# A change to a kernel

A Trainium2 kernel in raw Bass. Each change is traced through the code before it is run; then its result is given, and at the end why.

## The inputs

The reference program's inputs, by name, type and shape:

~~~text
x: float32 [4, 1024, 512]
ctx_1024: float32 [4, 1024, 512]
L0_xattn_Wq: float32 [512, 512]
L0_xattn_bq: float32 [512]
L0_xattn_Wk: float32 [512, 512]
L0_xattn_bk: float32 [512]
L0_xattn_Wv: float32 [512, 512]
L0_xattn_bv: float32 [512]
L0_xattn_Wo: float32 [512, 512]
L0_xattn_bo: float32 [512]
L0_xattn_gamma: float32 [512]
L0_xattn_beta: float32 [512]
L1_xattn_gamma: float32 [512]
L1_xattn_beta: float32 [512]
~~~

## The kernel

This version passes the check below.

~~~python
from contextlib import ExitStack
import concourse.bass as bass
from concourse import mybir
F32 = mybir.dt.float32
F32R = mybir.dt.float32r
ALU = mybir.AluOpType
ACT = mybir.ActivationFunctionType
AX = mybir.AxisListType
class Stream:
    def __init__(self, engine, sem):
        self.engine, self.sem, self.count, self.seen = engine, sem, 0, {}
    def wait(self, *marks):
        for sem, value in marks:
            if self.seen.get(id(sem), 0) < value:
                self.seen[id(sem)] = value
                self.engine.wait_ge(sem, value)
    def do(self, instruction):
        instruction(self.engine)
    def mark(self, instruction):
        self.count += 1
        instruction(self.engine).then_inc(self.sem, 1)
        return self.sem, self.count
class Landing:
    def __init__(self, sem):
        self.sem, self.count = sem, 0
    def dma(self, stream, start):
        self.count += 16
        stream.do(lambda e: start(e).then_inc(self.sem, 16))
    def mark(self):
        return self.sem, self.count
def build(nc, x, xT, ctx, ctxT, WqT, bq, WkT, bk, WvT, bv, WoT, bo, gamma0, beta0, gamma1, beta1, out):
    B, S, D = x.shape
    P = nc.NUM_PARTITIONS
    DK = 32
    QUAD = P // DK
    G = D // P
    CH = 256
    NC = S // CH
    TPC = CH // P
    KT = S // P
    STEPS = KT
    HALF = 512
    SCALE = float(DK) ** -0.5
    LN_EPS, ATTN_EPS = 1e-5, 1e-6
    LEAD = 3
    LAG = 6
    NQ, NP, NSTAGE = 3, 7, 2
    SPLIT = 3 * DK
    ROWS = SPLIT + 2 * QUAD
    UNITS = NC * G
    with ExitStack() as c:
        def sb(name, shape, dt=F32):
            return c.enter_context(nc.sbuf_tensor(name, shape, dt))
        def ps(name, cols):
            return c.enter_context(nc.psum_tensor(name, [P, cols], F32))
        def sem(name):
            return c.enter_context(nc.semaphore(name))
        wq = sb("wq", [P, G, D])
        wo = sb("wo", [P, G, D])
        k_stack = sb("k_stack", [P, G * QUAD, S], F32R)
        q_stack = sb("q_stack", [P, NQ, QUAD, CH], F32R)
        v_sb = sb("v_sb", [P, KT, D])
        xT_sb = sb("xT_sb", [P, 2, G, CH])
        stage_h = sb("stage_h", [P, NSTAGE, CH], F32R)
        stage_l = sb("stage_l", [P, NSTAGE, CH], F32R)
        outT = sb("outT", [P, 2, G, CH])
        kv_sb = sb("kv_sb", [P, G, D])
        ksum_sb = sb("ksum_sb", [P, D])
        x_nat = sb("x_nat", [P, 2, D])
        y_sb = sb("y_sb", [P, D])
        x1_sb = sb("x1_sb", [P, D])
        e_sb = sb("e_sb", [P, 2, D])
        phi_sb = sb("phi_sb", [P, D])
        phiT_sb = sb("phiT_sb", [P, D])
        rows_sb = {n: sb(n + "_row", [P, D]) for n in ("bv", "bo", "gamma0", "beta0", "gamma1", "beta1")}
        bq_col = sb("bq_col", [P, G])
        bk_col = sb("bk_col", [P, G])
        ident = sb("ident", [P, P])
        ones = sb("ones", [P, P])
        onehot = sb("onehot", [P, QUAD])
        maxes = sb("maxes", [P, 2, 2, TPC, QUAD])
        max_row = sb("max_row", [P, TPC, QUAD])
        neg_max = sb("neg_max", [P, 2, TPC, 2 * QUAD], F32R)
        stats = sb("stats", [P, 6])
        mean_var = sb("mean_var", [P, 2])
        var_eps = sb("var_eps", [P, 1])
        rstd = sb("rstd", [P, 1])
        shift = sb("shift", [P, 1])
        minus_half = sb("minus_half", [P, 1])
        z_sb = sb("z_sb", [P, 3])
        den_inverse = sb("den_inverse", [P, CH // DK])
        with ExitStack() as early:
            def sb_early(name, shape, dt=F32):
                return early.enter_context(nc.sbuf_tensor(name, shape, dt))
            wk = sb_early("wk", [P, G, D])
            wv = sb_early("wv", [P, G, D])
            ctxT_sb = sb_early("ctxT_sb", [P, G, S])
            k_high = sb_early("k_high", [P, HALF], F32R)
            k_low = sb_early("k_low", [P, HALF], F32R)
        p_ring = sb("p_ring", [P, NP, QUAD * CH])
        pair_sum = sb("pair_sum", [P, 2, QUAD * CH])
        quad_sum = sb("quad_sum", [P, QUAD * CH])
        scoreT = [ps(f"scoreT{i}", HALF) for i in range(3)]
        score = [ps(f"score{i}", HALF) for i in range(3)]
        acc = ps("acc", HALF)
        misc = ps("misc", HALF)
        pe, act, dve, pool, sp = (Stream(engine, sem(name)) for engine, name in (
            (nc.tensor, "pe"), (nc.scalar, "act"), (nc.vector, "dve"), (nc.gpsimd, "pool"), (nc.sync, "sp")))
        land = {n: Landing(sem("dma_" + n)) for n in
                ("wq", "wo", "wk0", "wk1", "wk2", "wk3", "wv", "rows", "cols", "xT0", "xT1", "ctxT0", "ctxT1",
                 "x_nat0", "x_nat1", "out0", "out1")}
        free = {}
        def released(name):
            return free.get(name, [])
        cleared = pool.mark(lambda e: e.memset(ident[:], 0.0))
        hot_cleared = pool.mark(lambda e: e.memset(onehot[:], 0.0))
        pool.wait(cleared)
        ident_ready = pool.mark(lambda e: e.affine_select(
            out=ident[:], in_=ident[:], compare_op=ALU.not_equal, fill=1.0, base=0,
            pattern=[[-1, P]], channel_multiplier=1))
        hot = hot_cleared
        for r in range(2):
            pool.wait(hot)
            hot = pool.mark(lambda e, r=r: e.affine_select(
                out=onehot[:], in_=onehot[:], compare_op=ALU.not_equal, fill=1.0,
                base=-(SPLIT + r * QUAD), pattern=[[-1, QUAD]], channel_multiplier=1))
        ones_ready = pool.mark(lambda e: e.memset(ones[:], 1.0))
        half_ready = pool.mark(lambda e: e.memset(minus_half[:], -0.5))
        dve.wait(hot)
        for g in range(G):
            hot_ready = dve.mark(lambda e, g=g: e.tensor_copy(
                k_stack[SPLIT:ROWS, g * QUAD:(g + 1) * QUAD, :],
                onehot[SPLIT:ROWS, :].unsqueeze(2).to_broadcast([2 * QUAD, QUAD, S])))
        for dst, src in ((bq_col, bq), (bk_col, bk)):
            land["cols"].dma(sp, lambda e, d=dst, s=src: e.dma_start(
                d[:], s.rearrange("(t p) -> p t", p=P), allow_slow_non_contiguous=True))
        land_cols = land["cols"].mark()
        land_rows = (land["rows"].sem, 6 * 16)
        def load_rest():
            for name, src in (("bv", bv), ("bo", bo), ("gamma0", gamma0), ("beta0", beta0),
                              ("gamma1", gamma1), ("beta1", beta1)):
                land["rows"].dma(sp, lambda e, n=name, s=src: e.dma_start(
                    rows_sb[n][:], s.partition_broadcast(P)))
            land["wq"].dma(sp, lambda e: e.dma_start(wq[:], WqT.rearrange("(t p) n -> p t n", p=P)))
            land["wo"].dma(sp, lambda e: e.dma_start(wo[:], WoT.rearrange("(t p) n -> p t n", p=P)))
            load_xT(0)
            load_xT(1)
        n_stage = [0]
        stage_land = [Landing(sem(f"dma_stage{i}")) for i in range(NSTAGE + 1)]
        def project_split(weight, bias, src, g, bank, bank_name, high_out, low_out, landed):
            pe.wait(*released(bank_name))
            for t in range(G - 1):
                pe.do(lambda e: e.matmul(bank, weight[:, t, g * P:(g + 1) * P], src[:, t, :],
                                         start=t == 0, stop=False))
                if t % 2:
                    yield
            projected = pe.mark(lambda e: e.matmul(bank, weight[:, G - 1, g * P:(g + 1) * P], src[:, G - 1, :],
                                                   start=False, stop=True))
            act.wait(projected, land_cols, *landed)
            high = act.mark(lambda e: e.activation(high_out, bank, ACT.Identity, bias=bias[:, g:g + 1]))
            dve.wait(projected, high, *landed)
            low = dve.mark(lambda e: e.scalar_tensor_tensor(
                out=low_out, in0=bank, scalar=bias[:, g:g + 1], in1=high_out.bitcast(F32),
                op0=ALU.add, op1=ALU.subtract))
            free[bank_name] = [high, low]
            yield projected, high, low
        def stack(high_src, low_src, high, low, parts, dst, landing):
            sp.wait(high, low)
            for j in range(QUAD):
                for r, part in enumerate(parts):
                    src = high_src if part == "h" else low_src
                    landing.dma(sp, lambda e: e.dma_start(
                        dst(j)[r * DK:(r + 1) * DK, :].bitcast(F32), src[j * DK:(j + 1) * DK, :].bitcast(F32)))
            return landing.mark()
        xT_ready, q_staged, q_ready = {}, {}, {}
        scores2_done = {}
        score1_done = {}
        def load_xT(chunk):
            b, k = divmod(chunk, NC)
            i = chunk % 2
            sp.wait(*released(f"xT{i}"))
            land[f"xT{i}"].dma(sp, lambda e: e.dma_start(
                xT_sb[:, i, :, :], xT[b, :, k * CH:(k + 1) * CH].rearrange("(t p) n -> p t n", p=P)))
            xT_ready[chunk] = land[f"xT{i}"].mark()
        def project_q(unit):
            chunk, g = divmod(unit, G)
            pe.wait(land["wq"].mark(), xT_ready[chunk])
            slot = n_stage[0] % NSTAGE
            n_stage[0] += 1
            for marks in project_split(
                wq, bq_col, xT_sb[:, chunk % 2, :, :], g, misc[:, 0:CH], "misc",
                stage_h[:, slot, :], stage_l[:, slot, :],
                    [stage_land[slot].mark(), stage_land[0].mark()]):
                yield
            projected, high, low = marks
            q_staged[unit] = slot, high, low
            if g == G - 1:
                free[f"xT{chunk % 2}"] = [projected]
                if chunk + 2 < B * NC:
                    load_xT(chunk + 2)
        def stack_q(unit):
            slot, high, low = q_staged[unit]
            i = unit % NQ
            sp.wait(*released(f"q_stack{i}"))
            q_ready[unit] = stack(stage_h[:, slot, :], stage_l[:, slot, :], high, low, "hhl",
                                  lambda j: q_stack[:, i, j, :], stage_land[slot])
        k_ready, v_ready, kv_ready = {}, {}, {}
        spare = [("scoreT0", scoreT[0]), ("scoreT1", scoreT[1]), ("scoreT2", scoreT[2]), ("acc", acc)]
        def keys_and_values(b, fill):
            sp.wait(*released("p_ring"))
            turned = lambda w, g: w[:, g * P:(g + 1) * P].rearrange("(t p) n -> p t n", p=P)
            wk_ready, wv_ready, loaded = [], [], []
            def load_wk(g):
                land[f"wk{g}"].dma(sp, lambda e: e.dma_start(wk[:, :, g * P:(g + 1) * P], turned(WkT, g)))
                wk_ready.append(land[f"wk{g}"].mark())
            def load_ctxT(h):
                cols = slice(h * HALF, (h + 1) * HALF)
                land[f"ctxT{h}"].dma(sp, lambda e: e.dma_start(
                    ctxT_sb[:, :, cols], ctxT[b, :, cols].rearrange("(t p) n -> p t n", p=P)))
                loaded.append(land[f"ctxT{h}"].mark())
            load_wk(0)
            load_ctxT(0)
            load_ctxT(1)
            land["wv"].dma(sp, lambda e: e.dma_start(wv[:], WvT.rearrange("(t p) n -> p t n", p=P)))
            for g in range(1, G):
                load_wk(g)
            if b == 0:
                load_rest()
            n = 0
            for g in range(G):
                for h in range(S // HALF):
                    name, bank = spare[n % len(spare)]
                    n += 1
                    if h == 0:
                        high_out, low_out = (s[:].rearrange("p a n -> p (a n)") for s in (stage_h, stage_l))
                        landing, landed = stage_land[0], [stage_land[0].mark(), stage_land[1].mark()]
                    else:
                        high_out, low_out = k_high[:], k_low[:]
                        landing, landed = stage_land[2], [stage_land[2].mark(), *released("p_ring")]
                    pe.wait(wk_ready[g], loaded[h])
                    *_, (_, high, low) = project_split(wk, bk_col, ctxT_sb[:, :, h * HALF:(h + 1) * HALF], g,
                                                 bank[:], name, high_out, low_out, landed)
                    sp.wait(*released("k_stack"))
                    k_ready[b, g] = k_ready.get((b, g), []) + [
                        stack(high_out, low_out, high, low, "hlh",
                              lambda j: k_stack[:, g * QUAD + j, h * HALF:(h + 1) * HALF], landing)]
                    fill(3)
                for t in range(g * KT // G, (g + 1) * KT // G):
                    name, bank = spare[n % len(spare)]
                    n += 1
                    pe.wait(land["wv"].mark(), *loaded, *released(name))
                    for f in range(G):
                        step = lambda e, f=f: e.matmul(bank[:], ctxT_sb[:, f, t * P:(t + 1) * P],
                                                       wv[:, f, :], start=f == 0, stop=f == G - 1)
                        pe.do(step) if f < G - 1 else None
                    projected = pe.mark(step)
                    dve.wait(projected, land_rows, *released("v_sb"))
                    v_ready[b] = dve.mark(lambda e: e.tensor_tensor(
                        v_sb[:, t, :], bank[:], rows_sb["bv"][:], ALU.add))
                    free[name] = [v_ready[b]]
                    fill(3)
            free["early"] = [projected, *(mark for g in range(G) for mark in k_ready[b, g])]
        def elu(src, src_ready, e_tile, e_name, dst, dst_name):
            act.wait(*src_ready, *released(e_name))
            below = act.mark(lambda e: e.activation(e_tile, src, ACT.Relu, scale=-1.0))
            yield
            act.wait(below)
            grown = act.mark(lambda e: e.activation(e_tile, e_tile, ACT.Exp, scale=-1.0))
            yield
            act.wait(grown)
            less = act.mark(lambda e: e.activation(e_tile, e_tile, ACT.Copy, bias=-1.0))
            yield
            dve.wait(less, *src_ready, *released(dst_name))
            done = dve.mark(lambda e: e.scalar_tensor_tensor(
                out=dst, in0=src, scalar=0.0, in1=e_tile, op0=ALU.max, op1=ALU.add))
            free[e_name] = [done]
            yield done
        def linear_sums(b, fill_pass1):
            banks = [scoreT[0], scoreT[1], scoreT[2], acc]
            phi = [phi_sb[:], phiT_sb[:]]
            names = ["phi", "phiT"]
            for t in range(KT):
                i = t % 2
                sp.wait(*released(f"x_nat{i}"))
                ctx_nat = x_nat[:, i, :]
                land[f"x_nat{i}"].dma(sp, lambda e: e.dma_start(ctx_nat, ctx[b, t * P:(t + 1) * P, :]))
                loaded = land[f"x_nat{i}"].mark()
                *_, done = elu(ctx_nat, [loaded], e_sb[:, i, :], f"e{i}", phi[i], names[i])
                pe.wait(done, loaded, ones_ready, *released("misc"),
                        *released("scoreT0"), *released("scoreT1"), *released("scoreT2"), *released("acc"))
                for d in range(G):
                    pe.do(lambda e, d=d: e.matmul(banks[d][:], phi[i][:, d * P:(d + 1) * P], ctx_nat,
                                                  start=t == 0, stop=t == KT - 1))
                summed = pe.mark(lambda e: e.matmul(misc[:], ones[:], phi[i],
                                                    start=t == 0, stop=t == KT - 1))
                free[names[i]] = [summed]
                free[f"x_nat{i}"] = [summed]
                fill_pass1(t)
            act.wait(summed, *released("kv"))
            dve.wait(summed, *released("kv"))
            kept = [act.mark(lambda e, d=d: e.activation(kv_sb[:, d, :], banks[d][:], ACT.Copy))
                    for d in range(G)]
            sums = dve.mark(lambda e: e.tensor_copy(ksum_sb[:], misc[:]))
            for name, mark in zip(("scoreT0", "scoreT1", "scoreT2", "acc", "misc"), (*kept, sums)):
                free[name] = [mark]
            kv_ready[b] = [kept[3], sums]
            return summed
        n_score = [0]
        shift_ready = {}
        maxed = {}
        def pass1(b, unit, i, h):
            j, t = divmod(i, TPC)
            g = unit % G
            slot = n_score[0] % 3
            n_score[0] += 1
            pe.wait(q_ready[unit], *k_ready[b, g], *released(f"score{slot}"))
            scored = pe.mark(lambda e: e.matmul(
                score[slot][:], q_stack[0:SPLIT, unit % NQ, j, t * P:(t + 1) * P],
                k_stack[0:SPLIT, g * QUAD + j, h * HALF:(h + 1) * HALF], start=True, stop=True))
            dve.wait(scored, *released(f"maxes{unit % 2}"))
            maxed[unit] = dve.mark(lambda e: e.reduce_max(
                maxes[:, unit % 2, h, t, j:j + 1], score[slot][:], AX.X))
            free[f"score{slot}"] = [maxed[unit]]
        def split_max(unit):
            u = unit % 2
            dve.wait(maxed[unit])
            whole = dve.mark(lambda e: e.tensor_tensor(max_row[:], maxes[:, u, 0], maxes[:, u, 1], ALU.max))
            free[f"maxes{u}"] = [whole]
            dve.wait(whole, *released(f"neg_max{u}"))
            high = dve.mark(lambda e: e.tensor_scalar(
                neg_max[:, u, :, 0:QUAD], max_row[:], -1.0, None, ALU.mult))
            dve.wait(high)
            return dve.mark(lambda e: e.scalar_tensor_tensor(
                out=neg_max[:, u, :, QUAD:2 * QUAD], in0=max_row[:], scalar=-1.0,
                in1=neg_max[:, u, :, 0:QUAD].bitcast(F32), op0=ALU.mult, op1=ALU.subtract))
        def place_max(unit, split):
            u, slot = unit % 2, n_score[0] % 3
            n_score[0] += 1
            pe.wait(split, ident_ready, *released(f"score{slot}"))
            for t in range(TPC):
                step = lambda e, t=t: e.matmul(
                    score[slot][SPLIT:ROWS, t * P:(t + 1) * P], neg_max[:, u, t, :].bitcast(F32), ident[:],
                    start=True, stop=True, tile_position=(0, SPLIT))
                pe.do(step) if t < TPC - 1 else None
            turned = pe.mark(step)
            free[f"neg_max{u}"] = [turned]
            act.wait(turned, *released(f"q_stack{unit % NQ}"))
            shift_ready[unit] = act.mark(lambda e: e.activation(
                q_stack[SPLIT:ROWS, unit % NQ, :, :],
                score[slot][SPLIT:ROWS, 0:CH].unsqueeze(1).to_broadcast([2 * QUAD, QUAD, CH]), ACT.Copy))
            free[f"score{slot}"] = [shift_ready[unit]]
        exped = {}
        paired = {}
        quads = {}
        p_free = {}
        def pass2(b, unit, kt, n, h):
            g = unit % G
            i = (2 * n + h) % 3
            pe.wait(shift_ready[unit], hot_ready, *released(f"scoreT{i}"))
            for j in range(2 * h, 2 * h + 2):
                step = lambda e: e.matmul(
                    scoreT[i][:, (j % 2) * CH:(j % 2 + 1) * CH],
                    k_stack[0:ROWS, g * QUAD + j, kt * P:(kt + 1) * P],
                    q_stack[0:ROWS, unit % NQ, j, :], start=True, stop=True)
                pe.do(step) if j % 2 == 0 else None
            scored = pe.mark(step)
            act.wait(scored, *p_free.get(n - NP, released("early")))
            exped[n] = act.mark(lambda e: e.activation(
                p_ring[:, n % NP, h * HALF:(h + 1) * HALF], scoreT[i][:], ACT.Exp, scale=SCALE))
            free[f"scoreT{i}"] = [exped[n]]
            scores2_done[unit] = scored
            free[f"q_stack{unit % NQ}"] = [scored]
        def add_pair(n):
            i = (n // 2) % 2
            pool.wait(exped[n], *released(f"pair{i}"), *released("early"))
            paired[n // 2] = pool.mark(lambda e: e.tensor_tensor(
                pair_sum[:, i, :], p_ring[:, (n - 1) % NP, :], p_ring[:, n % NP, :], ALU.add))
        def add_quad(n, h):
            cols = slice(h * HALF, (h + 1) * HALF)
            dve.wait(paired[n // 2], *released("quad"), *released("early"))
            quads[n // 4] = dve.mark(lambda e: e.tensor_tensor(
                quad_sum[:, cols], pair_sum[:, 0, cols], pair_sum[:, 1, cols], ALU.add))
            free["pair0"] = free["pair1"] = [quads[n // 4]]
        def value_product(b, unit, kt, n):
            pe.wait(exped[n], v_ready[b])
            if kt == 0:
                pe.wait(*released("acc"))
            for j in range(QUAD):
                head = (unit % G) * QUAD + j
                step = lambda e, j=j, head=head: e.matmul(
                    acc[j * DK:(j + 1) * DK, 0:CH], v_sb[:, kt, head * DK:(head + 1) * DK],
                    p_ring[:, n % NP, j * CH:(j + 1) * CH], start=kt == 0, stop=kt == KT - 1,
                    tile_position=(0, j * DK), skip_group_check=True)
                pe.do(step) if j < QUAD - 1 else None
            used = pe.mark(step)
            p_free[n] = [used, paired[n // 2]]
            return used
        def denominator(unit, n, first, last):
            pe.wait(quads[n // 4], ones_ready)
            for j in range(QUAD):
                step = lambda e, j=j: e.matmul(
                    acc[j * DK:(j + 1) * DK, CH:2 * CH], ones[:, 0:DK], quad_sum[:, j * CH:(j + 1) * CH],
                    start=False, stop=last, tile_position=(0, j * DK), skip_group_check=True)
                pe.do(step) if j < QUAD - 1 else None
            summed = pe.mark(step)
            free["quad"] = [summed]
            return summed
        out_done = {}
        def normalise(b, unit, summed):
            chunk, g = b * NC + unit // G % NC, unit % G
            i = chunk % 2
            dve.wait(summed, *released(f"outT{i}"))
            turned = dve.mark(lambda e: e.transpose(outT[:, i, g, :], acc[:, CH:2 * CH]))
            dve.wait(turned)
            inverse = dve.mark(lambda e: e.reciprocal(
                den_inverse[:], outT[:, i, g, :].rearrange("p (a b) -> p a b", b=DK)[:, :, 0]))
            dve.wait(inverse)
            back = dve.mark(lambda e: e.transpose(
                outT[:, i, g, :].rearrange("p (a b) -> p a b", b=DK),
                den_inverse[:].unsqueeze(2).to_broadcast([P, CH // DK, DK])))
            dve.wait(back)
            out_done[chunk] = dve.mark(lambda e: e.tensor_tensor(
                outT[:, i, g, :], acc[:, 0:CH], outT[:, i, g, :], ALU.mult))
            free["acc"] = [out_done[chunk]]
        def layer_norm(src, ready, gamma, beta, scratch, dst, dst_name):
            dve.wait(ready)
            counted = dve.mark(lambda e: e.bn_stats(stats[:], src))
            dve.wait(counted)
            aggregated = dve.mark(lambda e: e.bn_aggr(mean_var[:], stats[:]))
            dve.wait(aggregated)
            added = dve.mark(lambda e: e.tensor_scalar(var_eps[:], mean_var[:, 1:2], LN_EPS, None, ALU.add))
            yield
            pool.wait(added, half_ready)
            root = pool.mark(lambda e: e.tensor_tensor(rstd[:], var_eps[:], minus_half[:], ALU.pow))
            yield
            dve.wait(root)
            offset = dve.mark(lambda e: e.scalar_tensor_tensor(
                out=shift[:], in0=mean_var[:, 0:1], scalar=-1.0, in1=rstd[:], op0=ALU.mult, op1=ALU.mult))
            yield
            act.wait(offset)
            normal = act.mark(lambda e: e.activation(scratch, src, ACT.Identity, scale=rstd[:], bias=shift[:]))
            yield
            dve.wait(normal)
            scaled = dve.mark(lambda e: e.tensor_tensor(scratch, scratch, rows_sb[gamma][:], ALU.mult))
            yield
            pool.wait(scaled, *released(dst_name))
            yield pool.mark(lambda e: e.tensor_tensor(dst, scratch, rows_sb[beta][:], ALU.add))
        n_nat = [0]
        def finish_chunk(chunk):
            b, k = divmod(chunk, NC)
            for t in range(TPC):
                token = k * CH + t * P
                i = n_nat[0] % 2
                n_nat[0] += 1
                sp.wait(*released(f"x_nat{i}"))
                land[f"x_nat{i}"].dma(sp, lambda e: e.dma_start(x_nat[:, i, :], x[b, token:token + P, :]))
                loaded = land[f"x_nat{i}"].mark()
                pool.wait(loaded, land_rows)
                biased = pool.mark(lambda e: e.tensor_tensor(
                    x_nat[:, i, :], x_nat[:, i, :], rows_sb["bo"][:], ALU.add))
                yield
                pe.wait(out_done[chunk], land["wo"].mark(), *released("misc"))
                misc_open[0] = True
                for g in range(G):
                    step = lambda e: e.matmul(misc[:], outT[:, chunk % 2, g, t * P:(t + 1) * P],
                                              wo[:, g, :], start=g == 0, stop=g == G - 1)
                    if g < G - 1:
                        pe.do(step)
                        yield
                projected = pe.mark(step)
                misc_open[0] = False
                free[f"outT{chunk % 2}"] = [projected]
                dve.wait(projected, biased, *released("y"))
                y = dve.mark(lambda e: e.tensor_tensor(y_sb[:], misc[:], x_nat[:, i, :], ALU.add))
                free["misc"] = [y]
                free[f"x_nat{i}"] = [y]
                yield
                x1 = None
                for x1 in layer_norm(y_sb[:], y, "gamma0", "beta0", y_sb[:], x1_sb[:], "x1"):
                    yield
                free["y"] = [x1]
                yield
                for phi in elu(x1_sb[:], [x1], e_sb[:, 0, :], "e0", phi_sb[:], "phi"):
                    yield
                dve.wait(phi, *kv_ready[b])
                dotted = dve.mark(lambda e: e.tensor_tensor_reduce(
                    out=e_sb[:, 1, :], in0=phi_sb[:], in1=ksum_sb[:], scale=1.0, scalar=0.0,
                    op0=ALU.mult, op1=ALU.add, accum_out=z_sb[:, 0:1]))
                dve.wait(dotted)
                shifted = dve.mark(lambda e: e.tensor_scalar(z_sb[:, 1:2], z_sb[:, 0:1], ATTN_EPS, None, ALU.add))
                dve.wait(shifted)
                z = dve.mark(lambda e: e.reciprocal(z_sb[:, 2:3], z_sb[:, 1:2]))
                yield
                pe.wait(phi, ident_ready, *released("misc"))
                for d in range(G):
                    step = lambda e, d=d: e.matmul(
                        misc[:, d * P:(d + 1) * P], phi_sb[:, d * P:(d + 1) * P], ident[:],
                        start=True, stop=True, is_transpose=True)
                    pe.do(step) if d < G - 1 else None
                turned = pe.mark(step)
                free["phi"] = [turned, dotted]
                act.wait(turned, *released("phiT"))
                kept = act.mark(lambda e: e.activation(phiT_sb[:], misc[:], ACT.Copy))
                free["misc"] = [kept]
                yield
                pe.wait(kept, *kv_ready[b], *released("misc"))
                misc_open[0] = True
                for d in range(G):
                    step = lambda e: e.matmul(misc[:], phiT_sb[:, d * P:(d + 1) * P], kv_sb[:, d, :],
                                              start=d == 0, stop=d == G - 1)
                    if d < G - 1:
                        pe.do(step)
                        yield
                attended = pe.mark(step)
                misc_open[0] = False
                free["phiT"] = [attended]
                free["kv"] = [attended, dotted]
                dve.wait(attended, z, x1, *released("y"))
                y = dve.mark(lambda e: e.scalar_tensor_tensor(
                    out=y_sb[:], in0=misc[:], scalar=z_sb[:, 2:3], in1=x1_sb[:], op0=ALU.mult, op1=ALU.add))
                free["misc"] = [y]
                free["x1"] = [y]
                yield
                for result in layer_norm(y_sb[:], y, "gamma1", "beta1", y_sb[:], x_nat[:, i, :], f"x_nat{i}"):
                    yield
                free["y"] = [result]
                sp.wait(result)
                land[f"out{i}"].dma(sp, lambda e: e.dma_start(out[b, token:token + P, :], x_nat[:, i, :]))
                free[f"x_nat{i}"] = [land[f"out{i}"].mark()]
                yield
        background = []
        urgent = []
        misc_open = [False]
        def fill(pieces=1):
            for _ in range(pieces):
                queue = urgent if urgent and not misc_open[0] or not background else background
                if not queue:
                    return
                if next(queue[0], "done") == "done":
                    queue.pop(0)
        def first_queries(unit):
            yield from project_q(unit)
            stack_q(unit)
        for b in range(B):
            if b == 0:
                urgent.extend(first_queries(unit) for unit in range(NQ))
            keys_and_values(b, fill)
            while background or urgent:
                fill()
            first = b * UNITS
            total = UNITS * STEPS
            splits = {}
            def pass1_half(m, h):
                unit = m // STEPS
                if m % STEPS == 0 and h == 0 and 0 < m <= total:
                    place_max(first + unit - 1, splits[unit - 1])
                if m < total:
                    pass1(b, first + unit, m % STEPS, h)
                    if m % STEPS == STEPS - 1 and h == 1:
                        splits[unit] = split_max(first + unit)
            ahead = list(range(2 * (STEPS + LEAD)))
            def pass1_ahead(t):
                for _ in range(3 if t < KT - 1 else len(ahead)):
                    if ahead:
                        pass1_half(*divmod(ahead.pop(0), 2))
            linear_sums(b, pass1_ahead)
            last_value = None
            for n in range(total + LAG + 1):
                unit, kt = first + n // STEPS, n % STEPS
                pass1_half(n + STEPS + LEAD, 0)
                if n < total:
                    pass2(b, unit, kt, n, 0)
                fill()
                quad = n - 3
                if quad % 4 == 3 and 0 <= quad < total:
                    add_quad(quad, 0)
                value = n - LAG
                if 0 <= value < total:
                    last_value = value_product(b, first + value // STEPS, value % STEPS, value)
                pass1_half(n + STEPS + LEAD, 1)
                if n < total:
                    pass2(b, unit, kt, n, 1)
                if quad % 4 == 3 and 0 <= quad < total:
                    add_quad(quad, 1)
                pair = n - 1
                if pair % 2 and 0 < pair < total:
                    add_pair(pair)
                summed = n - 5
                if summed % 4 == 3 and 0 <= summed < total:
                    denominator(first + summed // STEPS, summed, summed % STEPS == 3,
                                summed % STEPS == STEPS - 1)
                if value % STEPS == STEPS - 1 and 0 <= value < total:
                    normalise(b, value // STEPS, last_value)
                    if (value // STEPS) % G == G - 1:
                        background.append(finish_chunk(b * NC + value // STEPS // G))
                fresh = unit + NQ
                if n < total and fresh < B * UNITS:
                    if kt == 2:
                        urgent.append(project_q(fresh))
                    if kt == STEPS - 1:
                        while urgent:
                            fill()
                        stack_q(fresh)
                fill()
            free["k_stack"] = [scores2_done[first + UNITS - 1]]
            free["v_sb"] = [last_value]
            free["p_ring"] = [last_value, quads[total // 4 - 1], paired[total // 2 - 1], *free["quad"]]
            p_free.clear()
        while background:
            fill()
        sp.wait(land["out0"].mark(), land["out1"].mark())
def kernel(x, ctx_1024, L0_xattn_Wq, L0_xattn_bq, L0_xattn_Wk, L0_xattn_bk, L0_xattn_Wv, L0_xattn_bv,
           L0_xattn_Wo, L0_xattn_bo, L0_xattn_gamma, L0_xattn_beta, L1_xattn_gamma, L1_xattn_beta):
    import numpy as np
    import concourse.bacc as bacc
    from concourse.bass_utils import run_bass_kernel_spmd
    def turned(a):
        return np.ascontiguousarray(np.swapaxes(np.asarray(a), -1, -2))
    ins = {
        "x_in": x, "xT_in": turned(x), "ctx_in": ctx_1024, "ctxT_in": turned(ctx_1024),
        "WqT_in": turned(L0_xattn_Wq), "bq_in": L0_xattn_bq, "WkT_in": turned(L0_xattn_Wk), "bk_in": L0_xattn_bk,
        "WvT_in": turned(L0_xattn_Wv), "bv_in": L0_xattn_bv, "WoT_in": turned(L0_xattn_Wo), "bo_in": L0_xattn_bo,
        "gamma0_in": L0_xattn_gamma, "beta0_in": L0_xattn_beta,
        "gamma1_in": L1_xattn_gamma, "beta1_in": L1_xattn_beta,
    }
    nc = bacc.Bacc("TRN2", target_bir_lowering=False, num_devices=1)
    arrays = {n: np.ascontiguousarray(a) for n, a in ins.items()}
    aps = [nc.dram_tensor(n, a.shape, mybir.dt.from_np(a.dtype), kind="ExternalInput").ap() for n, a in arrays.items()]
    res = nc.dram_tensor("res_out", arrays["x_in"].shape, F32, kind="ExternalOutput").ap()
    build(nc, *aps, res)
    return run_bass_kernel_spmd(nc, [arrays], core_ids=[0]).results[0]["res_out"]
~~~

## The check

Each version is built for the chip and then run in the instruction-level simulator with its race detector on. The run must end, and the outputs must be finite and agree with the reference within bounds. A version can fail by a data race, a semaphore race, a deadlock, NaN or inf, wrong values, a read of memory that it has not written, or a refusal by the build. The simulator fills memory that was never written with NaN and refuses most reads of bytes that still belong to an earlier tile.

## Change 1, to the kernel above

~~~diff
--- before.py
+++ after.py
@@ -43,7 +43,7 @@
     SCALE = float(DK) ** -0.5
     LN_EPS, ATTN_EPS = 1e-5, 1e-6
     LEAD = 3
-    LAG = 6
+    LAG = 5
     NQ, NP, NSTAGE = 3, 7, 2
     SPLIT = 3 * DK
     ROWS = SPLIT + 2 * QUAD
@@ -84,6 +84,7 @@
         stats = sb("stats", [P, 6])
         mean_var = sb("mean_var", [P, 2])
         var_eps = sb("var_eps", [P, 1])
+        neg_mean = sb("neg_mean", [P, 1])
         rstd = sb("rstd", [P, 1])
         shift = sb("shift", [P, 1])
         minus_half = sb("minus_half", [P, 1])
@@ -395,7 +396,7 @@
             used = pe.mark(step)
             p_free[n] = [used, paired[n // 2]]
             return used
-        def denominator(unit, n, first, last):
+        def denominator(unit, n, last):
             pe.wait(quads[n // 4], ones_ready)
             for j in range(QUAD):
                 step = lambda e, j=j: e.matmul(
@@ -428,20 +429,20 @@
             dve.wait(counted)
             aggregated = dve.mark(lambda e: e.bn_aggr(mean_var[:], stats[:]))
             dve.wait(aggregated)
+            dve.do(lambda e: e.tensor_scalar(neg_mean[:], mean_var[:, 0:1], -1.0, None, ALU.mult))
             added = dve.mark(lambda e: e.tensor_scalar(var_eps[:], mean_var[:, 1:2], LN_EPS, None, ALU.add))
             yield
             pool.wait(added, half_ready)
             root = pool.mark(lambda e: e.tensor_tensor(rstd[:], var_eps[:], minus_half[:], ALU.pow))
-            yield
-            dve.wait(root)
-            offset = dve.mark(lambda e: e.scalar_tensor_tensor(
-                out=shift[:], in0=mean_var[:, 0:1], scalar=-1.0, in1=rstd[:], op0=ALU.mult, op1=ALU.mult))
+            pool.wait(root)
+            offset = pool.mark(lambda e: e.tensor_tensor(shift[:], neg_mean[:], rstd[:], ALU.mult))
+            yield
             yield
             act.wait(offset)
             normal = act.mark(lambda e: e.activation(scratch, src, ACT.Identity, scale=rstd[:], bias=shift[:]))
             yield
-            dve.wait(normal)
-            scaled = dve.mark(lambda e: e.tensor_tensor(scratch, scratch, rows_sb[gamma][:], ALU.mult))
+            pool.wait(normal)
+            scaled = pool.mark(lambda e: e.tensor_tensor(scratch, scratch, rows_sb[gamma][:], ALU.mult))
             yield
             pool.wait(scaled, *released(dst_name))
             yield pool.mark(lambda e: e.tensor_tensor(dst, scratch, rows_sb[beta][:], ALU.add))
@@ -552,7 +553,7 @@
             splits = {}
             def pass1_half(m, h):
                 unit = m // STEPS
-                if m % STEPS == 0 and h == 0 and 0 < m <= total:
+                if m % STEPS == 1 and h == 0 and 1 < m <= total + 1:
                     place_max(first + unit - 1, splits[unit - 1])
                 if m < total:
                     pass1(b, first + unit, m % STEPS, h)
@@ -565,7 +566,7 @@
                         pass1_half(*divmod(ahead.pop(0), 2))
             linear_sums(b, pass1_ahead)
             last_value = None
-            for n in range(total + LAG + 1):
+            for n in range(total + LAG + 2):
                 unit, kt = first + n // STEPS, n % STEPS
                 pass1_half(n + STEPS + LEAD, 0)
                 if n < total:
@@ -574,9 +575,9 @@
                 quad = n - 3
                 if quad % 4 == 3 and 0 <= quad < total:
                     add_quad(quad, 0)
-                value = n - LAG
-                if 0 <= value < total:
-                    last_value = value_product(b, first + value // STEPS, value % STEPS, value)
+                for value in {0: [], 1: [n - LAG - 1, n - LAG]}.get((n - LAG) % STEPS, [n - LAG]):
+                    if 0 <= value < total:
+                        last_value = value_product(b, first + value // STEPS, value % STEPS, value)
                 pass1_half(n + STEPS + LEAD, 1)
                 if n < total:
                     pass2(b, unit, kt, n, 1)
@@ -585,14 +586,14 @@
                 pair = n - 1
                 if pair % 2 and 0 < pair < total:
                     add_pair(pair)
-                summed = n - 5
+                fill()
+                summed = n - LAG
                 if summed % 4 == 3 and 0 <= summed < total:
-                    denominator(first + summed // STEPS, summed, summed % STEPS == 3,
-                                summed % STEPS == STEPS - 1)
-                if value % STEPS == STEPS - 1 and 0 <= value < total:
-                    normalise(b, value // STEPS, last_value)
-                    if (value // STEPS) % G == G - 1:
-                        background.append(finish_chunk(b * NC + value // STEPS // G))
+                    divisors = denominator(first + summed // STEPS, summed, summed % STEPS == STEPS - 1)
+                    if summed % STEPS == STEPS - 1:
+                        normalise(b, summed // STEPS, divisors)
+                        if (summed // STEPS) % G == G - 1:
+                            background.append(finish_chunk(b * NC + summed // STEPS // G))
                 fresh = unit + NQ
                 if n < total and fresh < B * UNITS:
                     if kt == 2:
~~~

### Trace

1. The hunks in order.
 - `LAG` goes from 6 to 5: value products and `p_free`.
 - New `neg_mean` [P,1] in SBUF.
 - `denominator` drops an argument.
 - `layer_norm`: `neg_mean` comes from an unmarked DVE op; `shift` and the gamma multiply move to Pool.
 - `place_max` moves from `m % STEPS == 0` to `== 1`: score banks and `q_stack` rows 96:104.
 - The main loop gets one more trip.
 - Values are taken by a map that delays `value % 8 == 0` by one trip: `acc`.
 - A third `fill()` per trip; `summed = n - LAG`; `normalise` now waits on the denominator's mark.

2. Space. With S=1024, D=512, P=128, the permanent large tensors in KiB are wq+wo 16, k_stack 64, q_stack 12, v_sb 16, xT 8, stages 4, outT 8, kv 8, ksum 2, x_nat 4, y+x1+e+phi+phiT 12, rows 12: 166. The ring side is 28+8+4=40, above the early side's 36. That gives 206 KiB = 210944 bytes. The small tensors sum to 1452 bytes, plus 4 for `neg_mean`: 212400. The Trainium skill leaves about 208 KiB = 212992. If each small tensor is rounded to 32 bytes, they take 1696 and the total is 212640, still below. The builder's rounding is not shown; plain or 32-byte rounding both fit.

3. `neg_mean`: who orders its write before Pool's read? `dve.do(... neg_mean[:], mean_var[:, 0:1] ...)` follows `dve.wait(aggregated)`, so its input is complete. The next DVE instruction is `added`, which touches only `var_eps` and `mean_var[:,1:2]`. Pool runs `pool.wait(added, half_ready)`. The Trainium skill calls the VectorE queue strict FIFO, so the completion of `added` follows the unmarked write. Its same-engine stale-read warning concerns a reader on DVE with no wait, and DVE never reads `neg_mean`.

4. Pool neighbours. `root` writes `rstd`, then `pool.wait(root)`, then `offset` reads `rstd`. The warning about unsynchronised Q7 cores is met by that wait. The operands are fp32 [P,1] in SBUF, legal for a Pool `tensor_tensor`. `scaled` follows `pool.wait(normal)`, and the beta add follows `pool.wait(scaled, ...)`. The gamma row landed before `pool.wait(loaded, land_rows)` in `finish_chunk`. ACT waits on `offset`, which comes after `root`, `added` and the y write, so `src`, `rstd` and `shift` are all covered.

5. Can the next layer norm overwrite any of these too early? The second norm's y waits on `x1`, a Pool mark after `scaled`, which waited on `normal`, which waited on `offset`. Thus `neg_mean`, `var_eps`, `rstd` and `shift` have all been read. For the next token, y waits on `released("y") = [result]`, the same chain. No rewrite overtakes a read.

6. `place_max`. STEPS=8, total=128, m=n+11. Unit 0 is placed at m=9. `ahead` covers m=0..10, and `splits[0]` was made at m=7, h=1. Unit 1 goes at m=17, n=6, before pass2 of unit 1 at n=8. Unit 15 goes at m=129, n=118, before n=120, and `1 < m <= total + 1` admits 129. At 129, `pass1` is skipped by `m < total`. So `shift_ready` exists for every pass2.

7. Buffers behind the move. `neg_max` slot u%2 is rewritten by the split at m=8u+7, while unit u-2 was placed at m=8(u-1)+1, so its `turned` is the released mark. The score slot is taken by the running `n_score` with its release, and ACT's read is recorded in `free[score]`. `q_stack` rows 96:104 of slot u%3 wait for the last pass2 of unit u-3, traced at n=8u-17, before the placement at n=8u-2. The two matmuls write only partitions 96..103 of one bank, and pass1 re-enters that slot only after the mark. Ordered.

8. Value map. n=5: 0 mod 8, nothing. n=6: [0,1]. n=7: [2]. n=12: [7]. n=13: nothing. n=14: [8,9]. Last: n=132 gives 127, n=133 nothing, n=134 gives [128,129], refused by the range test. Python's modulus makes n=0 give residue 3 and value -5, also refused. Every value from 0 to 127 appears once.

9. Ring of 7 against the delayed values: is `p_free[n-7]` set in time? For v=8 the product is traced at n=14 and pass2(15) reads `p_free[8]` at n=15. Other v are traced at v+5, those with `v % 8 == 0` at v+6. Were it missing, the fallback would be `released("early")`; it never is in the steady state. `paired[v//2]` exists by n=v+2 at the latest. At the tail, `p_ring` release takes `last_value` (127) plus `free["quad"]` (denominator of 127), both made at n=132.

10. Accumulation in `acc`. Value kt=0 of unit u at n=8u+6 carries `start=True` and clears the bits of bank × quadrant. Denominator for summed=8u+3 comes at n=8u+8 with `start=False`, so columns 256:512 are overwritten on clear bits. Denominator for 8u+7 comes at n=8u+12, after value 8u+7 of the same trip. Were the new unit's first value at 8u+13 or 8u+14, it still follows the normalise; it is 8u+14.

11. `normalise` waits on `divisors`. That is the last PE matmul into `acc`, and MATMULs complete in program order per the Trainium skill, so all value products are in. DVE then reads `acc`; the next PE write waits at kt==0 on `released("acc") = out_done`. No PE/DVE bank meeting.

12. Quads. `add_quad(3)` at n=6, denominator(3) at n=8, `add_quad(7)` at n=10 waits on `free["quad"]`. Pair 5 at n=6 comes after `add_quad(3,1)` in the trip, so pair slot 0 is released. Group order holds.

13. The added `fill()`. It advances `misc` work. An unfinished `project_q` stays at the head of `urgent`, so background cannot cut in; `misc_open` holds off the reverse. None of this work touches `acc` or `quad_sum`. The yields in `layer_norm` keep their number. More fills only make `free["outT"]` known sooner.

14. Deadlock: each wait uses a mark already issued in trace order (`land_rows` after `load_rest`), so the emission order itself satisfies all waits.

15. Weighing: no fault found. The riskiest new access is Pool's read of `neg_mean` after an unmarked DVE write, closed by `pool.wait(added, half_ready)`; next is the tight ring, closed by `p_free[8]` being set at n=14. The residual risk is the SBUF margin. The forecast is that the version passes.

Verdict before the run: it passes the check (chance of passing: 90 in 100).

### Result

The version passed the check.

## Why change 1 passed

A near version failed with a data race:

~~~text
PsumBankConflict: PSUM bank conflict (core 0): DVE READ(acc) and the earlier PE WRITE(acc) both use PSUM bank 6, partitions 0-31, and nothing orders them: the earlier instruction is PE instruction #265 and engine DVE is only synchronized with PE instructions through #262.
Prior Instruction I-1034 :  PE Matmult out=[dt.float32@acc_set+256:[[512, 32], [1, 256]]] in=[dt.float32@quad_sum_set:[[1024, 128], [1, 256]], dt.float32@ones_set:[[128, 128], [1, 32]]] start_tensor_calc=False stop_tensor_calc=True tile_size=(128, 32) tile_position=(0, 0) 
[cut]
~~~

From that version to this one:

~~~diff
--- before.py
+++ after.py
@@ -590,7 +590,7 @@
                 summed = n - LAG
                 if summed % 4 == 3 and 0 <= summed < total:
-                    denominator(first + summed // STEPS, summed, summed % STEPS == STEPS - 1)
+                    divisors = denominator(first + summed // STEPS, summed, summed % STEPS == STEPS - 1)
                     if summed % STEPS == STEPS - 1:
-                        normalise(b, summed // STEPS, last_value)
+                        normalise(b, summed // STEPS, divisors)
                         if (summed // STEPS) % G == G - 1:
                             background.append(finish_chunk(b * NC + summed // STEPS // G))
~~~

The easiest place to break is the read of `acc` in `normalise`. `LAG` fell from 6 to 5 and `summed` is now `n - LAG`, so for unit 0 value product 7 and the denominator of step 7 both fall in trip n=12, value product first. `normalise` then transposes `acc[:, CH:2 * CH]`, the columns that the denominator writes.

The near version waited on `last_value`, the mark of a PE instruction issued before those matmuls. Its message names the pair: a `Matmult` reading `quad_sum` and `ones` into `acc` from column 256 at `tile_position=(0, 0)`, PE #265, with DVE synchronized only through #262. Nothing ordered DVE's read of bank 6 after it.

Here `divisors = denominator(...)` hands over the mark of the last of the four denominator matmuls, and `dve.wait(summed, ...)` in `normalise` waits on it. TensorE matmuls complete in program order by the Trainium skill, so the value products are covered too.

The starting kernel could wait on `last_value`: its denominator of step 7 came at n=12 and value product 7 at n=13. The deciding rule, from the message and the Trainium skill, is that two engines on one PSUM bank and quadrant must be ordered. The skill reports `PSUM_COLLISION` for such overlap; the near version was not run on a chip.

The trace in hindsight. The forecast was right. Step 11 decided it: `normalise` waits on `divisors`, the last PE matmul into `acc`, after step 10 had put the denominator of 8u+7 at n=8u+12 behind the value product of the same trip. One item of step 1 is false: the main loop gets no extra trip, since `total + LAG + 1` with `LAG = 6` and `total + LAG + 2` with `LAG = 5` both give 135 trips for `total` = 128. Nothing later in the trace rests on it, and the other steps hold. Step 2 rested on builder rounding that is not printed; the pass shows that the allocation fits, not which rounding is used. The tight ring of step 9 holds on a recount: `p_free[8]` is set at n=14 and read at n=15. The pass raises no objection to the unmarked `neg_mean` write of step 3; for the chip, that rests on VectorE's in-order queue and `pool.wait(added, half_ready)`.

To carry over. When a changed lag reorders two groups of matmuls into one PSUM bank, recompute which group is issued last and check that the reading engine waits on that group's mark.
